# A change to a kernel

A Trainium2 kernel in raw Bass. Each change is traced through the code before it is run; then its result is given, and at the end why.

## The inputs

From the reference program:

~~~python
kernel_name = 'mk_adaln_d1_jaxref_r4_52f4b9'
_drawn_inputs = setup_inputs
def setup_inputs(seed: int=0):
    np.random.seed(seed)
    _w = jnp.asarray
    def _L0_attn_setup():
        import jax, jax.numpy as jnp
        import numpy as np
        EPS = 1e-15
        HEAD_DIM = 32
        PAD_VAL = 1.0
        key = jax.random.key(seed)
        k1, k2, k3, k4 = jax.random.split(key, 4)
        B, N, C = (2, 1024, 512)
        s = 1.0 / np.sqrt(C).astype(np.float32)
        x = jax.random.normal(k1, (B, N, C), jnp.float32)
        w_qkv = jax.random.normal(k2, (3 * C, C), jnp.float32) * s
        w_proj = jax.random.normal(k3, (C, C), jnp.float32) * s
        b_proj = jax.random.normal(k4, (C,), jnp.float32) * 0.01
        return {'x': x, 'w_qkv': w_qkv, 'w_proj': w_proj, 'b_proj': b_proj}
    _L0_attn_in = _L0_attn_setup()
    def _L0_ffn_setup():
        import jax, jax.numpy as jnp
        import numpy as np
        TOP_K = 2
        key = jax.random.key(seed)
        ks = jax.random.split(key, 4)
        G, S, F, E, H = (4, 512, 512, 8, 512)
        return {'x': jax.random.normal(ks[0], (G, S, F), dtype=jnp.float32), 'router_logits': jax.random.normal(ks[1], (F, E), dtype=jnp.float32) * 0.02, 'gating_einsum': jax.random.normal(ks[2], (E, 2, H, F), dtype=jnp.float32) * 0.02, 'linear': jax.random.normal(ks[3], (E, H, F), dtype=jnp.float32) * 0.02, 'per_expert_scale': jnp.ones((E,), dtype=jnp.float32), 'router_scale': jnp.ones((F,), dtype=jnp.float32)}
    _L0_ffn_in = _L0_ffn_setup()
    _L0_c = _w((lambda *s: np.random.randn(*s).astype(np.float32) * 0.05)(2, 512))
    _L0_wmod = _w((lambda *s: np.random.randn(*s).astype(np.float32) * 0.05)(512, 6 * 512) * 512 ** (-0.5))
    _d = {'L0_attn_x': _L0_attn_in['x'], 'L0_attn_w_qkv': _L0_attn_in['w_qkv'], 'L0_attn_w_proj': _L0_attn_in['w_proj'], 'L0_attn_b_proj': _L0_attn_in['b_proj'], 'L0_ffn_router_logits': _L0_ffn_in['router_logits'], 'L0_ffn_gating_einsum': _L0_ffn_in['gating_einsum'], 'L0_ffn_linear': _L0_ffn_in['linear'], 'L0_ffn_per_expert_scale': _L0_ffn_in['per_expert_scale'], 'L0_ffn_router_scale': _L0_ffn_in['router_scale'], 'L0_c': _L0_c, 'L0_wmod': _L0_wmod}
    _x0 = _d['L0_attn_x']
    _d['L0_attn_x'] = jax.random.normal(jax.random.fold_in(jax.random.key(seed), 1), (2, 4096, 512), dtype=_x0.dtype)
    del _x0
    return _d
def setup_inputs(seed=0):
    import zlib
    import numpy as np
    out = dict(_drawn_inputs(seed))
    spreads = {'L0_ffn_per_expert_scale': (1.0, 0.6), 'L0_ffn_router_scale': (1.0, 0.6)}
    factors = {'L0_attn_w_qkv': 8.0,
     'L0_attn_w_proj': 7.993,
     'L0_attn_b_proj': 8.0,
     'L0_ffn_router_logits': 6.807,
     'L0_ffn_gating_einsum': 5.853,
     'L0_ffn_linear': 5.858,
     'L0_c': 4.628,
     'L0_wmod': 4.646}
    for name, (base, spread) in spreads.items():
        noise = np.random.default_rng([zlib.crc32(name.encode()), seed]).standard_normal(out[name].shape)
        drawn = base * np.exp(spread * noise) if base else spread * noise
        out[name] = jnp.asarray(drawn.astype(out[name].dtype))
    for name, factor in factors.items():
        out[name] = (out[name] * factor).astype(out[name].dtype)
    return out
~~~

## The kernel

This version passes the check below. Parts that the changes do not touch are left out, as marked.

~~~python
from contextlib import ExitStack
import numpy as np
import concourse.bass as bass
from concourse import mybir
F32 = mybir.dt.float32
F32R = mybir.dt.float32r
BF16 = mybir.dt.bfloat16
I32 = mybir.dt.int32
U32 = mybir.dt.uint32
ALU = mybir.AluOpType
ACT = mybir.ActivationFunctionType
AX = mybir.AxisListType
P = 128
B, S, C = 2, 4096, 512
E, H = 8, 512
HEAD = 32
NT = B * S
FC = C // P
# ... lines 19 to 27 left out
EW = FC * 2 * H + (H // P) * C
DOWN = FC * 2 * H
QW = 1536
QPE = EW // QW
KQW = 2 * FC * C // 4
UNIT = 512
PER_PIECE = QW // UNIT
BLK = 32
NBLK = P // BLK
# ... lines 37 to 40 left out
ITEMS = (2 * NT + E * (P - 1)) // P
# ... lines 42 to 45 left out
PASSES = ((0, 0), (0, 1), (1, 0))
def at_least(eng, sem, value):
    if isinstance(value, int) and value <= 0:
        return
    eng.wait_ge(sem, value)
class Steps:
    def __init__(self, eng, sem, each):
        self.eng, self.sem, self.each = eng, sem, each
# ... lines 54 to 59 left out
    def after(self, name, wait=at_least):
        wait(self.eng, self.sem, self.base + self.at[name])
    def settle(self, wait=at_least):
        wait(self.eng, self.sem, self.base + self.n)
    def end(self, missing=0):
        assert self.n == self.each - missing, (self.n, self.each)
def build(nc, x, c_t, wmod, wqkv, wproj, b_proj, r_w, r_scale, pes, moe_w, out):
# ... lines 67 to 70 left out
    ad = nc.dram_tensor("act_rows", (P, H), F32, kind="Internal").ap()
    keep, ph1, ph2, ph3 = ExitStack(), ExitStack(), ExitStack(), ExitStack()
    def sb(stack, name, shape, dt, side=None):
        return stack.enter_context(nc.sbuf_tensor(name, shape, dt, side=side) if side else nc.sbuf_tensor(name, shape, dt))
    def sem(name):
        return keep.enter_context(nc.semaphore(name))
    bank = [keep.enter_context(nc.psum_tensor(f"bank{i}", [P, 512], F32)) for i in range(8)]
    ident = sb(keep, "ident", [P, P], F32)
    before = sb(keep, "before", [P, P], BF16)
# ... lines 80 to 85 left out
    item_no = sb(keep, "item_no", [P, ITEMS], F32)
# ... lines 87 to 99 left out
    tables = sb(keep, "tables", [P, 3, ITEMS], I32)
# ... lines 101 to 166 left out
    ixf = sb(ph2, "ixf", [P, 2, TPG], F32)
    mkb = sb(ph2, "mkb", [P, TPG, E], BF16)
    se, rse, rn, rng, rrn = (sb(ph2, f"sum_{i}", [P, TPG], F32) for i in range(5))
    dest = [sb(ph2, f"dest{i}", [P, 2, TPG], U32) for i in range(2)]
    cnt, ntl, cend = (sb(ph2, f"cnt_{i}", [P, E], F32) for i in range(3))
    cnti = sb(ph2, "cnti", [P, E], I32)
    ntli = sb(ph2, "ntli", [P, E], I32)
    it_e, it_r, it_t, it_k = (sb(ph2, f"it_{i}", [P, ITEMS], F32) for i in range(4))
    ph2.close()
    xrow = [sb(ph3, f"xrow{i}", [P, C], F32) for i in range(RING)]
    x_t = [sb(ph3, f"x_t_{k}", [P, C], F32R) for k in ("hi", "lo")]
    act_t = [sb(ph3, f"act_t_{k}", [P, H], F32R) for k in ("hi", "lo")]
    gact = sb(ph3, "gact", [P, H], F32)
    hact = sb(ph3, "hact", [P, H], F32)
    meta = [sb(ph3, f"meta{i}", [P, META], F32) for i in range(RING)]
    cur_w = sb(ph3, "cur_w", [P, 1], F32)
    cur_tok = [sb(ph3, f"cur_tok{i}", [P, 1], U32) for i in range(2)]
    in_b1 = sb(ph3, "in_b1", [P, 1], F32)
    in_b0 = sb(ph3, "in_b0", [P, 1], F32)
    gb0 = sb(ph3, "gb0", [P, C], F32)
    gbr = sb(ph3, "gbr", [P, C], F32)
    orow = [sb(ph3, f"orow{i}", [P, C], F32) for i in range(2)]
    arow = sb(ph3, "arow", [P, H], F32)
    sb(ph3, "spare", [P, C + RING * (ROW - C)], F32)
    wbuf = sb(ph3, "wbuf", [P, 2 * 2 * EW], F32R)
    def f32(ap):
        return ap.bitcast(F32)
    T_B, QK_B, ZK_B = bank[0:2], bank[2:4], bank[4:8]
# ... lines 195 to 201 stand in the diff
    s_qst, s_wst, s_zst = sem("q_stored"), sem("split_stored"), sem("zero_stored")
    s_passed = sem("waits_passed")
    s_id, s_vset, s_cexp, s_silu, s_modpe, s_modrow, s_colpe, s_col = (
        sem("ident_ready"), sem("vector_setup"), sem("c_exp_ready"), sem("silu_ready"), sem("mod_product"),
        sem("mod_row_ready"), sem("mod_col_turned"), sem("mod_col_ready"))
    s_gab = sem("gab_ready")
    s_hi, s_lo, s_elo = sem("split_hi"), sem("qkv_split_lo"), sem("expert_split_lo")
    s_var, s_seed, s_z, s_ln = sem("var_ready"), sem("rstd_seed"), sem("z_ready"), sem("ln1_step")
    s_T, s_hf, s_hhi, s_hlo = sem("z_turned"), sem("h_ready"), sem("h_hi_ready"), sem("h_lo_ready")
    s_q, s_qe = sem("q_done"), sem("q_taken")
    s_k, s_ke, s_klo, s_ksum1 = sem("k_done"), sem("k_taken"), sem("k_lo_ready"), sem("k_added")
    s_zhi, s_zlo, s_zk, s_zka = sem("z_hi_ready"), sem("z_lo_ready"), sem("zk_done"), sem("zk_added")
    s_vp, s_ksb, s_saks, s_hk = sem("v_proj_weights_loaded"), sem("key_sums_spread"), sem("sa_sums_ready"), sem("hk_ready")
    s_aln = sem("scalar_ln_step")
    s_prep, s_kvm, s_kvt, s_mp, s_mf, s_mhi, s_mlo, s_sel = (
        sem("prep_step"), sem("kv_ready"), sem("kv_done"), sem("kvp_done"),
        sem("kvp_ready"), sem("kvp_hi_ready"), sem("kvp_lo_ready"), sem("sel_ready"))
    s_q2, s_x2, s_x1st, s_ksum = sem("q_back"), sem("x_back"), sem("x1_stored"), sem("ksum_ready")
    s_den, s_dene, s_aden, s_rec0, s_recstep, s_rec, s_rechi, s_reclo, s_rb, s_on = (
        sem("den_done"), sem("den_taken"), sem("scalar_den_step"), sem("recip_seed"), sem("recip_step"), sem("recip_ready"),
        sem("recip_hi_ready"), sem("recip_lo_ready"), sem("recip_spread"), sem("on_ready"))
    s_onhi, s_onlo, s_y, s_xb, s_x1 = sem("on_hi_ready"), sem("on_lo_ready"), sem("proj_done"), sem("xb_ready"), sem("x1_ready")
    s_step2, s_var2, s_seed2, s_aln2 = sem("vector_step2"), sem("var2_ready"), sem("rstd2_seed"), sem("scalar_ln2_step")
    s_h2, s_sq, s_h2t, s_h2te = sem("h2_ready"), sem("sq_ready"), sem("h2_turned"), sem("h2t_ready")
    s_lgp, s_lgt, s_lg = sem("logits_done"), sem("logits_taken"), sem("logits_turned")
    s_var3, s_seed3, s_aln3, s_ex, s_dl = sem("rms_ready"), sem("rms_seed"), sem("scalar_rms_step"), sem("exp_ready"), sem("logits_less_max")
    s_mk, s_rank, s_ranku = sem("mask_ready"), sem("rank_done"), sem("rank_taken")
    s_rowm, s_free, s_dest = sem("row_numbers"), sem("rows_cleared"), sem("dest_ready")
# ... lines 230 to 233 left out
    s_g, s_u, s_ga, s_h, s_ht, s_hthi, s_htlo = sem("gate_done"), sem("up_done"), sem("gelu_ready"), sem("act_ready"), sem("act_turned"), sem("act_hi_ready"), sem("act_lo_ready")
    s_hst, s_ar = sem("act_stored"), sem("act_rows_loaded")
    s_o, s_cur, s_gb0, s_gbr, s_or, s_add = sem("down_done"), sem("cur_ready"), sem("gb0_ready"), sem("gb_rows_step"), sem("out_rows_ready"), sem("rows_added")
    def raw_loads(g, s, odd):
        return 6 * g + 6 if odd else 6 * g + (4, 8)[s]
    def wait_apart(eng, sem, value):
        at_least(eng, sem, value)
        if not isinstance(value, int):
            eng.sem_inc(s_passed, 1)
# ... lines 243 to 246 left out
    def run_groups1(eng, group1, between=None):
# ... lines 248 to 251 left out
        with eng.Fori(1, GPB // 2 - 1) as j:
# ... lines 253 to 256 left out
        with eng.Fori(GPB // 2, NG // 2 - 2) as j:
            group1(2 * j + 1, 1, 1)
            group1(2 * j + 2, 0, 1)
        for g in range(NG - 3, NG):
            group1(g, g % 2, 1)
    def batch_after(g, b):
        return (g + 1) // GPB if isinstance(g, int) else b
    def ends_batch(g):
        return isinstance(g, int) and g == GPB
    def run_groups2(eng, group2, before_last=None):
        for g in range(3):
            group2(g, g % 2)
        with eng.Fori(1, (NG - 4) // 2) as j:
            group2(2 * j + 1, 1)
            group2(2 * j + 2, 0)
        for g in range(NG - 3, NG):
            if before_last and g == NG - 1:
                before_last()
            group2(g, g % 2)
    def run_items(eng, item):
        for i in range(1, RING + 2):
            item(i, i % RING)
        with eng.Fori(1, (ITEMS - 3) // RING) as j:
            for u in range(RING):
                item(RING * j + 2 + u, (2 + u) % RING)
        item(ITEMS - 1, (ITEMS - 1) % RING)
    assert (ITEMS - 3) % RING == 0
    def batch_of(g):
        return g // GPB if isinstance(g, int) else (g >> 3) & 1
    assert GPB == 8
# ... lines 287 to 292 stand in the diff
        eng.wait_ge(s_qst, 16 * NG)
        eng.wait_ge(s_wst, 32 * E * QPE)
        eng.wait_ge(s_gab, B)
    def phase2_over(eng):
        for t in range(TPG):
            eng.wait_ge(s_scat[t], SCAT * NG)
        eng.wait_ge(s_pad0, 16)
        eng.wait_ge(s_x1st, 16 * NG)
        eng.wait_ge(s_zst, 32)
        eng.wait_ge(s_it, ITEM_STEPS)
    ITEM_STEPS = 5 + E - 1 + 11
    block = keep.enter_context(nc.Block())
    @block.sync
    def _(sp):
        sp.dma_start(c_sb[:, :], c_t).then_inc(s_c, 16)
        def load_wmod(m):
            if m in (2, 3, 5):
                sp.wait_ge(s_modpe, 3 if m == 5 else m - 1)
            sp.dma_start(mod_stage[m][:, :, :], wmod[:, m * C:(m + 1) * C].rearrange("(f p) n -> p f n", p=P)).then_inc(s_mod[m], 16)
        load_wmod(0)
        sp.dma_start(xg[:, :, :], group_rows(x, 0)).then_inc(s_x, 16)
        load_wmod(1)
        for f in range(FC):
            at_least(sp, s_lo, f - 1)
            sp.dma_start(raw[:, f % 2, 0:KQW], wqkv[:, f * KQW:(f + 1) * KQW]).then_inc(s_raw[f % 2], 16)
        def load_x1(g):
            sp.wait_ge(s_T, TPG * g)
            sp.wait_ge(s_zlo, TPG * g)
            sp.dma_start(xg[:, :, :], group_rows(x, g)).then_inc(s_x, 16)
        load_x1(1)
        def load_expert_raw(g, s, odd):
# ... lines 324 to 328 left out
            for kind in range(3):
# ... lines 330 to 333 left out
                for b in range(NBLK):
                    unit = 2 * FC + b if kind == 2 else 2 * b + kind
                    col = unit % PER_PIECE * UNIT
                    sp.dma_start(raw[b * BLK:(b + 1) * BLK, s, at:at + n * UNIT].rearrange("c (f n) -> c f n", f=n),
                                 moe_w[bass.ds((g - odd) * 2 * P + unit // PER_PIECE * P + f * BLK, n * BLK),
# ... lines 339 to 373 left out
        run_groups1(sp, group1, between=other_weights)
# ... lines 375 to 389 left out
        sp.dma_start(xs[E * CAP:E * CAP + P, :], padrow[:, :]).then_inc(s_zst, 16)
        def group2(g, par):
            more = has(g, 2)
            if more:
                load_q(g + 2, par)
            sp.wait_ge(s_x1, TPG * (g + 1))
            sp.dma_start(group_rows(out, g), x1[:, :, :]).then_inc(s_x1st, 16)
            if more:
                load_x(g + 2, par)
        def early_weights():
            sp.wait_ge(s_on, HG * NG)
            for q in range(EARLY):
                sp.wait_ge(s_x1, TPG * (NG - 1) + q)
                load_piece(sp, 0, 0, q)
        run_groups2(sp, group2, before_last=early_weights)
        for q in range(EARLY, QPE):
            load_piece(sp, 0, 0, q)
        phase2_over(sp)
        def load_rows(i, at):
            if not isinstance(i, int) or i >= RING:
                wait_apart(sp, s_xt, i - RING + 1)
                wait_apart(sp, s_cur, 2 * (i - RING + 1))
            r = sp.value_load(tables[0:1, 0, bass.ds(i, 1)], min_val=0, max_val=E * CAP)
            for b in range(NBLK):
                sp.dma_start(xrow[at][b * BLK:(b + 1) * BLK, :].rearrange("i (a n) -> i a n", a=NBLK),
                             xs[bass.ds(r, P), b * P:(b + 1) * P].rearrange("(a i) n -> i a n", a=NBLK)).then_inc(s_xr[at], 16)
            sp.dma_start(meta[at][:, :], xs[bass.ds(r, P), W_AT:W_AT + META]).then_inc(s_xr[at], 16)
        def turn_over_act(i):
# ... lines 418 to 428 stand in the diff
            load_rows(i, i)
        def step(i, at):
            turn_over_act(i - AHEAD)
            load_rows(i, at)
        step(AHEAD, AHEAD)
        with sp.Fori(0, (ITEMS - RING) // RING) as j:
            for u in range(RING):
                step(RING * (j + 1) + u, u)
        for i in range(ITEMS - ITEMS % RING, ITEMS):
            step(i, i % RING)
        for i in range(ITEMS - AHEAD, ITEMS):
            turn_over_act(i)
        sp.wait_ge(s_add, 16 * ITEMS)
    @block.gpsimd
    def _(pool):
        pool.memset(ident[:, :], 0.0).then_inc(s_id, 1)
        pool.memset(before[:, :], 1.0).then_inc(s_id, 1)
        pool.memset(ones[:, :], 1.0).then_inc(s_id, 1)
        pool.memset(headmask[:, :], 1.0).then_inc(s_id, 1)
        pool.memset(inhead[:, :, :], 1.0).then_inc(s_id, 1)
        pool.wait_ge(s_id, 5)
        pool.affine_select(out=ident[:, :], in_=ident[:, :], compare_op=ALU.not_equal, fill=1.0, base=0,
                           pattern=[[-1, P]], channel_multiplier=1).then_inc(s_id, 1)
        pool.affine_select(out=before[:, :], in_=before[:, :], compare_op=ALU.is_gt, fill=0.0, base=0,
                           pattern=[[1, P]], channel_multiplier=-1).then_inc(s_id, 1)
        blocks = headmask[:, :].rearrange("p (a n) -> p a n", n=HEAD)
        pool.affine_select(out=blocks, in_=blocks, compare_op=ALU.is_ge, fill=0.0, base=0,
                           pattern=[[-HEAD, P // HEAD], [0, HEAD]], channel_multiplier=1).then_inc(s_id, 1)
# ... lines 457 to 468 left out
        pool.iota(item_no[:, :], [[1, ITEMS]], base=0, channel_multiplier=0, allow_small_or_imprecise_dtypes=True).then_inc(s_id, 1)
        pool.iota(tok_no[:, :], [[P, TPG]], base=0, channel_multiplier=1, allow_small_or_imprecise_dtypes=True).then_inc(s_id, 1)
        pool.memset(ones_f[:, :], 1.0).then_inc(s_id, 1)
        def low_expert(g, s):
            pool.wait_ge(s_hi, FC + 2 * g + s + 1)
            pool.tensor_tensor(sp_hl[1][:, :], raw[:, s, :], f32(sp_hl[0][:, :]), ALU.subtract).then_inc(s_elo, 1)
        def low_z(g, t):
            pool.wait_ge(s_zhi, TPG * g + t + 1)
            pool.tensor_tensor(z_hl[1][:, t, :], xg[:, t, :], f32(z_hl[0][:, t, :]), ALU.subtract).then_inc(s_zlo, 1)
        def low_k(g, t):
            pool.wait_ge(s_ke, TPG * g + t + 1)
            pool.tensor_tensor(k_hl[t % 2][1][:, :], k_f[t % 2][:, :], f32(k_hl[t % 2][0][:, :]), ALU.subtract).then_inc(s_klo, 1)
# ... lines 481 to 535 left out
        def low_on(g, par, j):
            pool.wait_ge(s_onhi, HG * g + j + 1)
            pool.tensor_tensor(on[par][1][:, j, :], onf[j % 2][:, :], f32(on[par][0][:, j, :]), ALU.subtract).then_inc(s_onlo, 1)
# ... lines 539 to 592 left out
        pool.wait_ge(s_add, 16 * ITEMS)
    @block.scalar
    def _(act):
# ... lines 596 to 598 left out
        def split_hi(loads, half, dst, width=QW):
            act.wait_ge(s_raw[half], 16 * loads)
            act.activation(dst, raw[:, half, 0:width], ACT.Copy).then_inc(s_hi, 1)
# ... lines 602 to 612 left out
        def hi1(g, t, par):
            act.wait_ge(s_hf, TPG * g + t + 1)
            act.activation(h_t[par][0][:, :, t * P:(t + 1) * P], hf[t % 2][:, :, :], ACT.Copy).then_inc(s_hhi, 1)
        def high_z(g, t):
            act.wait_ge(s_z, TPG * g + t + 1)
            at_least(act, s_zk, TPG * (g - 1) + t + 1)
            act.activation(z_hl[0][:, t, :], xg[:, t, :], ACT.Copy).then_inc(s_zhi, 1)
# ... lines 620 to 633 left out
        def sa_sums(b, bc, tile):
            act.wait_ge(s_ksb, b + 1)
            for f in range(FC):
                at = f * B + b
                act.activation(tile[:, f, :], bc[:, :], ACT.Copy, scale=modcol[:, at:at + 1]).then_inc(s_saks, 1)
# ... lines 639 to 681 left out
        def kvp_hi(b, parts):
            for a in parts:
                act.wait_ge(s_mf, HG * b + a + 1)
                act.activation(kvp[0][:, b, a, :], kvp_f[b][a], ACT.Copy).then_inc(s_mhi, 1)
        def den_out(g):
# ... lines 687 to 689 left out
            act.activation(den[:, :], D_B[0:HEADS, :], ACT.Copy, bias=DEN_EPS).then_inc(s_dene, 1)
# ... lines 691 to 695 left out
        def rec_hi(g):
            act.wait_ge(s_rec, g + 1)
            at_least(act, s_rb, HG * g)
            act.activation(rec_hl[0][:, :], rec[:, :], ACT.Copy).then_inc(s_rechi, 1)
        def on_hi(g, par, j):
            act.wait_ge(s_on, HG * g + j + 1)
            at_least(act, s_y, TPG * (g - 1))
            act.activation(on[par][0][:, j, :], onf[j % 2][:, :], ACT.Copy).then_inc(s_onhi, 1)
        def seed2(g, half):
            h = slice(2 * half, 2 * half + 2)
            aln2.begin(2 * g + half)
            act.wait_ge(s_var2, 2 * g + half + 1)
# ... lines 708 to 717 left out
        def h2t_copy(g, t):
            act.wait_ge(s_h2t, TPG * g + t + 1)
            act.activation(h2t[:, t, :], H2_B[t % 2][:, :], ACT.Copy).then_inc(s_h2te, 1)
        def logits_out(g):
            act.wait_ge(s_lgp, g + 1)
            at_least(act, s_lg, g)
            act.activation(lg_t[:, :], D_B[0:E, :], ACT.Copy).then_inc(s_lgt, 1)
# ... lines 725 to 761 left out
                h2t_copy(g, 0)
                h2t_copy(g, 1)
            square(g, 2, par)
            square(g, 3, par)
            if not before_it:
                kvp_hi(1, range(HG))
        kvp_hi(0, range(HG))
        den_out(0)
        rec_hi(0)
        on_hi(0, 0, 0)
        on_hi(0, 0, 1)
        den_out(1)
        on_hi(0, 0, 2)
        on_hi(0, 0, 3)
        sa_sums(1, H2_B[0], h2t)
        run_groups2(act, group2)
        for t in range(2, TPG):
            h2t_copy(NG - 1, t)
        rms_seed(NG - 1)
        logits_out(NG - 1)
        exps(NG - 1)
        phase2_over(act)
        act.preload_act_table(ACT.Gelu_apprx_tanh)
        def x_hi(i, at):
            act.wait_ge(s_xt, i + 1)
            at_least(act, s_u, i)
            act.activation(x_t[0][:, :], XT_B[at % 2][:, :], ACT.Copy).then_inc(s_xthi, 1)
        def gelu(i):
            act.wait_ge(s_g, i + 1)
# ... lines 791 to 799 stand in the diff
        def next_weights(i):
            e = act.value_load(tables[0:1, 1, bass.ds(i, 1)], min_val=0, max_val=E - 1)
            of_e = act.value_load(tables[0:1, 2, bass.ds(i, 1)], min_val=0, max_val=ITEMS)
            with act.If(e > 0):
                with act.If(e < E - 1):
                    with act.If(of_e < 1):
                        wait_apart(act, s_w, 16 * QPE * (e + 1))
                        wait_apart(act, s_o, i)
                        nxt = act.value_load(tables[0:1, 1, bass.ds(i, 1)], min_val=0, max_val=E - 2) + 1
                        for q in range(QPE):
                            load_piece(act, nxt, nxt & 1, q)
        x_hi(0, 0)
        act.wait_ge(s_w, 16 * QPE)
        for q in range(QPE):
            load_piece(act, 1, 1, q)
# ... lines 815 to 820 stand in the diff
            if not isinstance(i, int) or i < ITEMS - 1:
# ... lines 822 to 827 stand in the diff
    def _(dve):
        tt, ts, stt = dve.tensor_tensor, dve.tensor_scalar, dve.scalar_tensor_tensor
        setup = Steps(dve, s_vset, 0)
        setup.begin(0)
        dve.wait_ge(s_c, 16)
        dve.wait_ge(s_cexp, 1)
        setup.did(ts(c_exp[:, :], c_exp[:, :], 1.0, None, ALU.add))
        setup.settle()
        setup.did(dve.reciprocal(c_exp[:, :], c_exp[:, :]))
        setup.settle()
        tt(silu_c[:, :], c_sb[:, :], c_exp[:, :], ALU.mult).then_inc(s_silu, 1)
        lns = Steps(dve, s_ln, 2 * TPG + 3)
        def stats1(g):
            lns.begin(g)
            dve.wait_ge(s_x, 16 * (g + 1))
            for t in range(TPG):
                lns.did(dve.bn_stats(st[:, t, :], xg[:, t, :]))
            lns.settle(wait_apart)
            for t in range(TPG):
                lns.did(dve.bn_aggr(mv[:, t, :], st[:, t, :]))
            lns.settle()
            ts(ve[:, :], mv[:, :, 1], LN_EPS, None, ALU.add).then_inc(s_var, 1)
            dve.wait_ge(s_seed, g + 1)
            newton(lns, y0[:, :], ve[:, :], nt1[:, :], nt2[:, :])
            for t in range(TPG):
                ts(xg[:, t, :], xg[:, t, :], mv[:, t, 0:1], nt2[:, t:t + 1], ALU.subtract, ALU.mult).then_inc(s_z, 1)
            lns.end()
        def newton(steps, y, v, a, res):
            steps.did(tt(a, y, y, ALU.mult))
# ... lines 857 to 869 left out
        def low_h(g, t, par):
            dve.wait_ge(s_hhi, TPG * g + t + 1)
            dve.wait_ge(s_hf, TPG * g + t + 1)
            tt(h_t[par][1][:, :, t * P:(t + 1) * P], hf[t % 2][:, :, :], f32(h_t[par][0][:, :, t * P:(t + 1) * P]), ALU.subtract).then_inc(s_hlo, 1)
        def mod_part(m):
# ... lines 875 to 880 left out
            else:
# ... lines 882 to 885 left out
                setup.did(tt(mod_row[:, m, :], src, mod_tmp[:, :], ALU.mult))
                setup.settle()
                stt(mod_row[:, m, :], mod_row[:, m, :], 0.25, mod_tmp[:, :], ALU.max, ALU.mult).then_inc(s_modrow, 1)
        def kq_lo(f):
            dve.wait_ge(s_hi, f + 1)
            dve.wait_ge(s_raw[f % 2], 16 * (f // 2 + 1))
            cols = slice(f * KQW, (f + 1) * KQW)
            tt(wq[1][:, cols], raw[:, f % 2, 0:KQW], f32(wq[0][:, cols]), ALU.subtract).then_inc(s_lo, 1)
# ... lines 894 to 911 left out
        def add_zk(g):
# ... lines 913 to 916 left out
            for f in range(FC):
                if first:
                    last = dve.tensor_copy(zk[:, f, :], ZK_B[f][:, :])
                else:
                    last = tt(zk[:, f, :], zk[:, f, :], ZK_B[f][:, :], ALU.add)
            last.then_inc(s_zka, 1)
        def keep_ksums(b, cols):
            dve.wait_ge(s_ksb, b + 1)
            tt(ksums[:, b, :, :], inhead[:, :, :], cols[:, 0:FC].unsqueeze(2).to_broadcast([P, FC, HEADS]), ALU.mult).then_inc(s_prep, 1)
# ... lines 926 to 931 left out
        def keep_kv(b, src):
            dve.wait_ge(s_kvt, b + 1)
            tt(kv[:, b, :].rearrange("p (a n) -> p a n", a=HG), src[:, :].rearrange("p (a n) -> p a n", a=HG),
               headmask[:, :].unsqueeze(1).to_broadcast([P, HG, P]), ALU.mult).then_inc(s_kvm, 1)
        def group1(g, par, b):
# ... lines 937 to 945 left out
            if not more:
                for s in range(2):
                    dve.wait_ge(s_hi, FC + 2 * g + s + 1)
                    tt(sp_hl[1][:, :], raw[:, s, :], f32(sp_hl[0][:, :]), ALU.subtract).then_inc(s_elo, 1)
# ... lines 950 to 978 left out
        def rec_lo(g):
            dve.wait_ge(s_rechi, g + 1)
            tt(rec_hl[1][:, :], rec[:, :], f32(rec_hl[0][:, :]), ALU.subtract).then_inc(s_reclo, 1)
        def divide(g, par, j):
            dve.wait_ge(s_rb, HG * g + j + 1)
            at_least(dve, s_onlo, HG * g + j - 1)
            tt(onf[j % 2][:, :], RB_B[j % 2][:, :], qb[par][:, j, :], ALU.mult).then_inc(s_on, 1)
        def kvp_of(b, a):
            dve.wait_ge(s_mp, HG * b + a + 1)
            tt(kvp_f[b][a], M_B[b][a][:, :], modbc[:, b, 0, :], ALU.mult).then_inc(s_mf, 1)
        def kvp_lo(b):
            for a in range(HG):
                dve.wait_ge(s_mhi, HG * b + a + 1)
                tt(kvp[1][:, b, a, :], kvp_f[b][a], f32(kvp[0][:, b, a, :]), ALU.subtract).then_inc(s_mlo, 1)
# ... lines 993 to 998 left out
        def residual(g, t, par):
# ... lines 1000 to 1003 left out
            tt(x1[:, t, :], Y_B[t % 2][:, :], xb[par][:, t, :], ALU.add).then_inc(s_x1, 1)
# ... lines 1005 to 1010 left out
        def halves(half):
            return slice(2 * half, 2 * half + 2)
        def var2(half):
            h = halves(half)
            turn.after(f"moments{2 * half + 1}")
            ts(ve2[:, h], mv2[:, h, 1], LN_EPS, None, ALU.add).then_inc(s_var2, 1)
        def seed_squared(g, half):
            h = halves(half)
            dve.wait_ge(s_seed2, 2 * g + half + 1)
            turn.did(tt(na2[:, h], y2[:, h], y2[:, h], ALU.mult), f"yy{half}")
        def seed_error(half):
            h = halves(half)
            turn.after(f"yy{half}")
            turn.did(stt(na2[:, h], na2[:, h], -0.5, ve2[:, h], ALU.mult, ALU.mult), f"vyy{half}")
        def rstd2_of(half):
            h = halves(half)
            turn.after(f"vyy{half}")
            turn.did(stt(rstd2[:, h], na2[:, h], 1.5, y2[:, h], ALU.add, ALU.mult), f"rstd{half}")
# ... lines 1029 to 1031 left out
        def centred(g, t):
# ... lines 1033 to 1035 left out
            turn.did(stt(lnt[t % 2][:, :], x1[:, t, :], mv2[:, t, 0:1], mod_row_of(g, 2), ALU.subtract, ALU.mult), f"centred{t}")
# ... lines 1037 to 1045 left out
        def rms_seed_squared(g):
            dve.wait_ge(s_seed3, g + 1)
            turn.did(tt(na3[:, :], y3[:, :], y3[:, :], ALU.mult), "yy_rms")
# ... lines 1049 to 1064 left out
        def less_max():
            turn.after("largest")
            tt(dl[:, :, :], lg[:, :, :], mx[:, :, 0:1].to_broadcast([P, TPG, E]), ALU.subtract).then_inc(s_dl, 1)
# ... lines 1068 to 1074 left out
        def one_hot():
            turn.after("two")
            turn.did(tt(oh[:, :, :, :], iota_e[:, :].unsqueeze(1).unsqueeze(1).to_broadcast([P, 2, TPG, E]),
                      ixf[:, :, :].unsqueeze(3).to_broadcast([P, 2, TPG, E]), ALU.is_equal), "one_hot")
        def mask():
            turn.after("one_hot")
            tt(mkb[:, :, :], oh[:, 0, :, :], oh[:, 1, :, :], ALU.add).then_inc(s_mk, 1)
# ... lines 1082 to 1084 left out
        def exp_chosen(g):
            dve.wait_ge(s_mk, g + 1)
            turn.did(tt(em[:, :, :], ex[:, :, :], mkb[:, :, :], ALU.mult), "exp_chosen")
# ... lines 1088 to 1090 left out
        def probs():
            turn.after("exp_sum_recip")
            turn.did(tt(ip[:, :, :], em[:, :, :], per_row(rse[:, :]), ALU.mult), "probs")
# ... lines 1094 to 1096 left out
        def scaled():
            turn.did(tt(wts[:, :, :], ip[:, :, :], per_expert(pes_bc[:, :]), ALU.mult), "scaled")
# ... lines 1099 to 1104 left out
        def weights(par):
            turn.after("renorm_recip")
            turn.did(tt(rows[par][:, :, W_AT:W_AT + E], wts[:, :, :], per_row(rrn[:, :]), ALU.mult), "weights")
        def places(g):
            dve.wait_ge(s_rank, g + 1)
            turn.did(tt(pos[:, :, :], R_B[:, TPG * E:2 * TPG * E].rearrange("p (t e) -> p t e", e=E), per_expert(next_row[:, :]), ALU.add), "places")
        def next_places():
            turn.after("places")
            tt(next_row[:, :], next_row[:, :], R_B[:, 2 * TPG * E:2 * TPG * E + E], ALU.add).then_inc(s_ranku, 1)
        def places_chosen():
            turn.after("places")
            turn.did(tt(chosen[:, :, :, :], pos[:, :, :].unsqueeze(1).to_broadcast([P, 2, TPG, E]), oh[:, :, :, :], ALU.mult), "chosen")
# ... lines 1117 to 1122 left out
        def group2(g, par):
# ... lines 1124 to 1210 left out
            if router and not last:
                weights(1 - par)
# ... lines 1213 to 1218 left out
            if router and last:
# ... lines 1220 to 1222 left out
                weights(1 - par)
# ... lines 1224 to 1236 left out
        tt(rw[:, :, :], rw[:, :, :], rscale[:, :].unsqueeze(2).to_broadcast([P, FC, E]), ALU.mult).then_inc(s_prep, 1)
# ... lines 1238 to 1243 left out
        def low_on(j):
            dve.wait_ge(s_onhi, j + 1)
            tt(on[0][1][:, j, :], onf[j % 2][:, :], f32(on[0][0][:, j, :]), ALU.subtract).then_inc(s_onlo, 1)
# ... lines 1247 to 1273 left out
        weights(1)
# ... lines 1275 to 1288 left out
        step(tt(cnt[:, :], next_row[:, :], list_at[:, :], ALU.subtract))
# ... lines 1290 to 1293 left out
        for e in range(1, E):
            step(tt(cend[:, e:e + 1], cend[:, e - 1:e], ntl[:, e:e + 1], ALU.add))
        lies = [h2t[:, 0:2, :].rearrange("p a n -> p (a n)")[:, 0:ITEMS * (E - 1)].rearrange("p (i e) -> p i e", e=E - 1),
                h2t[:, 2:4, :].rearrange("p a n -> p (a n)")[:, 0:ITEMS * (E - 1)].rearrange("p (i e) -> p i e", e=E - 1)]
        def all_experts(ap):
            return ap[:, 0:E - 1].unsqueeze(1).to_broadcast([P, ITEMS, E - 1])
        step(tt(lies[0], item_no[:, :].unsqueeze(2).to_broadcast([P, ITEMS, E - 1]), all_experts(cend[:, :]), ALU.is_ge))
        its.did(dve.tensor_reduce(it_e[:, :], lies[0], AX.X, ALU.add))
        step(tt(lies[1], lies[0], all_experts(ntl[:, :]), ALU.mult))
        step(dve.tensor_reduce(it_t[:, :], lies[1], AX.X, ALU.add))
        step(tt(it_k[:, :], item_no[:, :], it_t[:, :], ALU.subtract))
        step(ts(it_r[:, :], it_e[:, :], float(CAP), -float(E * CAP), ALU.mult, ALU.add))
        step(stt(it_r[:, :], it_k[:, :], float(P), it_r[:, :], ALU.mult, ALU.add))
        step(stt(it_r[:, :], item_no[:, :], cend[:, E - 1:E], it_r[:, :], ALU.is_lt, ALU.mult))
        step(ts(tables[:, 0, :], it_r[:, :], float(E * CAP), None, ALU.add))
        its.did(dve.tensor_copy(tables[:, 1, :], it_e[:, :]))
        its.did(dve.tensor_copy(tables[:, 2, :], it_k[:, :]))
        its.end()
        phase2_over(dve)
        def turn_x(i, at):
            dve.wait_ge(s_xr[at], 16 * (NBLK + 1) * ((i // RING if isinstance(i, int) else i >> 2) + 1))
            at_least(dve, s_xtlo, i - 1)
            dve.transpose(XT_B[at % 2][:, :].rearrange("c (f a i) -> c a f i", f=FC, a=NBLK),
                          xrow[at][:, :].rearrange("i (a f c) -> i a f c", a=NBLK, f=FC)).then_inc(s_xt, 1)
        def x_lo(i, at):
            dve.wait_ge(s_xthi, i + 1)
            at_least(dve, s_u, i)
            tt(x_t[1][:, :], XT_B[at % 2][:, :], f32(x_t[0][:, :]), ALU.subtract).then_inc(s_xtlo, 1)
        def glu(i):
            dve.wait_ge(s_u, i + 1)
# ... lines 1324 to 1337 stand in the diff
            e = dve.value_load(tables[0:1, 1, bass.ds(i, 1)], min_val=0, max_val=E - 1)
            at_least(dve, s_or, i)
            at_least(dve, s_add, 16 * (i - 1))
            gbs.did(dve.tensor_copy(cur_w[:, :], meta[at][:, bass.ds(e, 1)]))
            gbs.did(dve.tensor_copy(cur_tok[at % 2][:, :], meta[at][:, E:E + 1].bitcast(U32)))
            gbs.settle()
            ts(in_b0[:, :], cur_tok[at % 2][:, :], float(S), None, ALU.is_lt).then_inc(s_cur, 1)
            ts(in_b1[:, :], cur_tok[at % 2][:, :], float(S), None, ALU.is_ge).then_inc(s_cur, 1)
            dve.wait_ge(s_cur, 2 * (i + 1))
            dve.wait_ge(s_gb0, i + 1)
            gbs.did(stt(gbr[:, :], modbc[:, 1, 3, :], in_b1[:, 0:1], gb0[:, :], ALU.mult, ALU.add))
            dve.wait_ge(s_o, i + 1)
            gbs.settle()
            stt(orow[at % 2][:, :], O_B[:, :], cur_w[:, 0:1], gbr[:, :], ALU.mult, ALU.mult).then_inc(s_or, 1)
            gbs.end()
        turn_x(0, 0)
        x_lo(0, 0)
        turn_x(1, 1)
        glu(0)
        x_lo(1, 1)
# ... lines 1358 to 1372 stand in the diff
        mm = pe.matmul
        pe.wait_ge(s_silu, 1)
        def mod_part(m):
            pe.wait_ge(s_mod[m], 16)
            if m >= 4:
                pe.wait_ge(s_modrow, m - 1)
            for f in range(FC):
                last = mm(MOD_B[m][0:B, :], silu_c[:, f * B:(f + 1) * B], mod_stage[m][:, f, :], start=(f == 0), stop=(f == FC - 1))
            last.then_inc(s_modpe, 1)
        def turn(g, t):
            pe.wait_ge(s_z, TPG * g + t + 1)
            at_least(pe, s_hf, TPG * g + t - 1)
            for f in range(FC):
                last = pe.transpose(T_B[t % 2][:, f * P:(f + 1) * P], xg[:, t, f * P:(f + 1) * P], ident[:, :])
            last.then_inc(s_T, 1)
        mod_part(0)
        mod_part(1)
        pe.wait_ge(s_id, 6)
        turn(0, 0)
        turn(0, 1)
        pe.wait_ge(s_modrow, 2)
        for r in range(2 * FC):
            last = pe.transpose(ZK_B[0][:, r * B:(r + 1) * B], mod_row[:, r // FC, r % FC * P:(r % FC + 1) * P], ident[0:B, 0:B])
        last.then_inc(s_colpe, 1)
        turn(0, 2)
        turn(0, 3)
        def product(dst, parts, n, stationary, moving):
            k = 0
            for f in range(n):
                for a, b in PASSES[:parts]:
                    last = mm(dst, stationary(a, f), moving(b, f), start=(k == 0), stop=(k == parts * n - 1))
                    k += 1
            return last
        def k_product(g, t, par):
# ... lines 1407 to 1411 left out
            product(QK_B[t % 2][:, :], 3, FC, lambda a, f: h_t[par][a][:, f, t * P:(t + 1) * P],
                    lambda b, f: wq[b][:, f * C:(f + 1) * C]).then_inc(s_k, 1)
        def q_product(g, j, par):
# ... lines 1415 to 1420 left out
            product(dst[j % 2][:, :], 3, FC, lambda a, f: wq[a][:, (FC + f) * C + j * P:(FC + f) * C + (j + 1) * P],
                    lambda b, f: h_t[par][b][:, f, :]).then_inc(s_q, 1)
        def zk_product(g, t):
# ... lines 1424 to 1429 left out
            for f in range(FC):
                for a, b in PASSES:
                    last = mm(ZK_B[f][:, :], z_hl[a][:, t, f * P:(f + 1) * P], k_hl[t % 2][b][:, :],
                              start=(t == 0 and (a, b) == PASSES[0]), stop=(t == TPG - 1 and (a, b) == PASSES[-1]), skip_group_check=True)
            last.then_inc(s_zk, 1)
        def key_sums(b, bc, cols):
            pe.wait_ge(s_ksum1, TPG * GPB * (b + 1))
            mm(bc[:, :], ones_f[:, :], k_sum[:, :], start=True, stop=True)
            for a in range(FC):
                last = mm(cols[:, a:a + 1], k_sum[:, a * P:(a + 1) * P], ones_f[:, 0:1], start=True, stop=True)
            last.then_inc(s_ksb, 1)
        def values_keys(b, dst):
            pe.wait_ge(s_hk, FC * (b + 1))
            pe.wait_ge(s_vp, 32)
            for a in range(HG):
                cols = slice(a * P, (a + 1) * P)
                for f in range(FC):
                    last = mm(dst[:, cols], wv_f[:, f, cols], zk[:, f, cols], start=(f == 0), stop=(f == FC - 1))
# ... lines 1448 to 1493 left out
        def denominators(g, par, meanwhile=None):
# ... lines 1495 to 1498 left out
            for f in range(FC):
                if meanwhile and f == FC // 2:
                    meanwhile()
                last = mm(D_B[0:HEADS, :], ksum_now[:, f, :], qb[par][:, f, :], start=(f == 0), stop=(f == FC - 1))
            last.then_inc(s_den, 1)
        def spread(g, j):
# ... lines 1505 to 1508 left out
            for k in range(2):
                last = mm(RB_B[j % 2][:, :], sel[:, j * P:(j + 1) * P], rec_hl[k][:, :], start=(k == 0), stop=(k == 1))
            last.then_inc(s_rb, 1)
        def project_sums(b, a):
# ... lines 1513 to 1515 left out
            mm(M_B[b][a][:, :], kv[:, b, a * P:(a + 1) * P], wproj_f[:, a, :], start=True, stop=True).then_inc(s_mp, 1)
# ... lines 1517 to 1525 left out
        def rank(g):
            pe.wait_ge(s_mk, g + 1)
            for t in range(TPG):
                dst = R_B[:, (TPG + t) * E:(TPG + t + 1) * E]
                for s in range(t):
                    mm(dst, ones[:, :], mkb[:, s, :], start=(s == 0), stop=False)
                mm(dst, before[:, :], mkb[:, t, :], start=(t == 0), stop=True)
            for t in range(TPG):
                last = mm(R_B[:, 2 * TPG * E:2 * TPG * E + E], ones[:, :], mkb[:, t, :], start=(t == 0), stop=(t == TPG - 1))
            last.then_inc(s_rank, 1)
        def project(g, par, t):
# ... lines 1537 to 1540 left out
            product(Y_B[t % 2][:, :], 3, FC, lambda a, f: on[par][a][:, f, t * P:(t + 1) * P],
# ... lines 1542 to 1549 left out
        def logits_of(g, a, b):
# ... lines 1551 to 1553 left out
            for f in range(FC):
                last = mm(D_B[0:E, a * P:b * P], rw[:, f, :], h2t[:, a:b, f * P:(f + 1) * P], start=(f == 0), stop=(f == FC - 1))
# ... lines 1556 to 1593 left out
            if has(g, 2):
                denominators(g + 2, par, meanwhile=(lambda: rank(g - 1)) if before_it else None)
            elif before_it:
                rank(g - 1)
            if not before_it:
                project_sums(1, 3)
        run_groups2(pe, group2)
        half = TPG // 2
        for t in range(half):
            turn_h2(NG - 1, 1, t)
        logits_of(NG - 1, 0, half)
        for t in range(half, TPG):
            turn_h2(NG - 1, 1, t)
        logits_of(NG - 1, half, TPG).then_inc(s_lgp, 1)
        turn_logits(NG - 1)
        rank(NG - 1)
        phase2_over(pe)
        def expert_of(i):
            return pe.value_load(tables[0:1, 1, bass.ds(i, 1)], min_val=0, max_val=E - 1)
        def weights(e, at):
            base = pe.snap((e & 1) * (2 * EW), min_val=0, max_val=2 * EW)
            return lambda k, f: wbuf[:, bass.ds(base + (at(f) // QW * 2 * QW + k * QW + at(f) % QW), 512)]
        def gate(i, e):
            pe.wait_ge(s_xtlo, i + 1)
            pe.wait_ge(s_w, 16 * QPE * (e + 1))
            at_least(pe, s_ga, i)
            product(G_B[:, :], 3, FC, lambda a, f: x_t[a][:, f * P:(f + 1) * P], weights(e, lambda f: f * H)).then_inc(s_g, 1)
        def up(i, e):
# ... lines 1622 to 1630 stand in the diff
        def item(i, at):
            e, e_before = expert_of(i), expert_of(i - 1)
            gate(i, e)
            up(i, e)
            down(i - 1, e_before)
        run_items(pe, item)
        down(ITEMS - 1, expert_of(ITEMS - 1))
    ph3.close()
    keep.close()
def laid_out(i):
    def chunks(a):
        return np.ascontiguousarray(a.reshape(-1, P, a.shape[1]).transpose(1, 0, 2).reshape(P, -1))
    gate = i["L0_ffn_gating_einsum"].transpose(0, 3, 1, 2).reshape(E, C, 2 * H)
    experts = np.stack([np.concatenate([chunks(gate[e]), chunks(i["L0_ffn_linear"][e])], axis=1) for e in range(E)])
    experts = np.ascontiguousarray(experts.reshape(E, P, QPE, QW).transpose(0, 2, 1, 3).reshape(E * QPE * P, QW))
    return {
        "x": np.ascontiguousarray(i["L0_attn_x"].reshape(NT, C)),
        "c_t": chunks(i["L0_c"].T),
        "wmod": np.ascontiguousarray(i["L0_wmod"]),
        "wqkv": np.concatenate([chunks(i["L0_attn_w_qkv"][k * C:(k + 1) * C].T) for k in (1, 0, 2)], axis=1),
        "wproj": chunks(i["L0_attn_w_proj"].T),
        "b_proj": np.ascontiguousarray(i["L0_attn_b_proj"]),
        "r_w": chunks(i["L0_ffn_router_logits"]),
        "r_scale": chunks(i["L0_ffn_router_scale"].reshape(C, 1)),
        "pes": np.ascontiguousarray(i["L0_ffn_per_expert_scale"]),
        "moe_w": experts,
    }
def kernel(**inputs):
# ... lines 1659 to 1667 left out
~~~

## The check

Each version is built for the chip and then run in the instruction-level simulator with its race detector on. The run must end, and the outputs must be finite and agree with the reference within bounds. A version can fail by a data race, a semaphore race, a deadlock, NaN or inf, wrong values, a read of memory that it has not written, or a refusal by the build. The simulator fills memory that was never written with NaN and refuses most reads of bytes that still belong to an earlier tile.

## Change 1, to the kernel above

~~~diff
--- before.py
+++ after.py
@@ -195,7 +195,7 @@
     MOD_B = [*QK_B, *ZK_B[0:2], *ZK_B[0:2]]
     Y_B, H2_B, RB_B, D_B, R_B = bank[0:2], bank[2:4], bank[4:6], bank[6], bank[7]
     M_B = [bank[0:4], [*bank[2:4], bank[7], bank[2]]]
-    XT_B, HT_B, G_B, U_B, O_B = [bank[0], bank[5]], bank[1], bank[2], bank[3], bank[4]
+    XT_B, HT_B, G_B, U_B, O_B = [bank[0], bank[5]], [bank[1], bank[6]], bank[2], bank[3], bank[4]
     s_c, s_x, s_const = sem("c_loaded"), sem("x_loaded"), sem("const_loaded")
     s_raw, s_mod = [sem("raw_even"), sem("raw_odd")], [sem(f"wmod{m}_loaded") for m in range(6)]
     s_modst, s_modbc = sem("mod_stored"), sem("modbc_loaded")
@@ -287,6 +287,12 @@
     def load_piece(eng, e, half, q):
         eng.dma_start(f32(wbuf[:, bass.ds(half * 2 * EW + q * 2 * QW, 2 * QW)]),
                       wd[bass.ds((e * QPE + q) * P, P), :]).then_inc(s_w, 16)
+    def act_rows_back(eng, i, half):
+        wait_apart(eng, s_ht, 2 * i)
+        wait_apart(eng, s_hst, 16 * (i + 1))
+        for b in range(2 * half, 2 * half + 2):
+            eng.dma_start(arow[b * BLK:(b + 1) * BLK, :].rearrange("i (a n) -> i a n", a=NBLK),
+                          ad[:, b * P:(b + 1) * P].rearrange("(a i) n -> i a n", a=NBLK)).then_inc(s_ar, 16)
     def phase1_over(eng):
         eng.wait_ge(s_zk, TPG * NG)
         eng.wait_ge(s_ksum1, TPG * NG)
@@ -418,11 +424,7 @@
             wait_apart(sp, s_ar, 16 * NBLK * i)
             wait_apart(sp, s_h, i + 1)
             sp.dma_start(ad[:, :], hact[:, :]).then_inc(s_hst, 16)
-            wait_apart(sp, s_ht, i)
-            wait_apart(sp, s_hst, 16 * (i + 1))
-            for b in range(NBLK):
-                sp.dma_start(arow[b * BLK:(b + 1) * BLK, :].rearrange("i (a n) -> i a n", a=NBLK),
-                             ad[:, b * P:(b + 1) * P].rearrange("(a i) n -> i a n", a=NBLK)).then_inc(s_ar, 16)
+            act_rows_back(sp, i, 0)
         load_rows(0, 0)
         sp.wait_ge(s_pad, 16 * (E - 1))
         for i in range(1, AHEAD):
@@ -791,9 +793,11 @@
             at_least(act, s_h, i)
             act.activation(gact[:, :], G_B[:, :], ACT.Gelu_apprx_tanh).then_inc(s_ga, 1)
         def act_hi(i):
-            act.wait_ge(s_ht, i + 1)
-            at_least(act, s_o, i)
-            act.activation(act_t[0][:, :], HT_B[:, :], ACT.Copy).then_inc(s_hthi, 1)
+            for h in range(2):
+                cols = slice(h * 2 * P, (h + 1) * 2 * P)
+                act.wait_ge(s_ht, 2 * i + h + 1)
+                at_least(act, s_o, i)
+                act.activation(act_t[0][:, cols], HT_B[h][:, 0:2 * P], ACT.Copy).then_inc(s_hthi, 1)
         def gb_rows(i):
             act.wait_ge(s_cur, 2 * (i + 1))
             act.activation(gb0[:, :], modbc[:, 0, 3, :], ACT.Copy, scale=in_b0[:, 0:1]).then_inc(s_gb0, 1)
@@ -815,6 +819,7 @@
         gelu(0)
         x_hi(1, 1)
         def item(i, at):
+            act_rows_back(act, i - 1, 1)
             next_weights(i - 1)
             gelu(i)
             act_hi(i - 1)
@@ -822,6 +827,7 @@
                 x_hi(i + 1, at + 1)
             gb_rows(i - 1)
         run_items(act, item)
+        act_rows_back(act, ITEMS - 1, 1)
         act_hi(ITEMS - 1)
         gb_rows(ITEMS - 1)
     @block.vector
@@ -1324,14 +1330,15 @@
             dve.wait_ge(s_ga, i + 1)
             at_least(dve, s_hst, 16 * i)
             tt(hact[:, :], U_B[:, :], gact[:, :], ALU.mult).then_inc(s_h, 1)
-        def turn_act(i):
+        def turn_act(i, h):
             dve.wait_ge(s_ar, 16 * NBLK * (i + 1))
-            at_least(dve, s_htlo, i)
-            dve.transpose(HT_B[:, :].rearrange("c (f a i) -> c a f i", f=FC, a=NBLK),
-                          arow[:, :].rearrange("i (a f c) -> i a f c", a=NBLK, f=FC)).then_inc(s_ht, 1)
-        def act_lo(i):
-            dve.wait_ge(s_hthi, i + 1)
-            tt(act_t[1][:, :], HT_B[:, :], f32(act_t[0][:, :]), ALU.subtract).then_inc(s_htlo, 1)
+            at_least(dve, s_htlo, 2 * i)
+            dve.transpose(HT_B[h][:, 0:2 * P].rearrange("c (f a i) -> c a f i", f=2, a=NBLK),
+                          arow[:, :].rearrange("i (a f c) -> i a f c", a=NBLK, f=FC)[:, :, 2 * h:2 * h + 2, :]).then_inc(s_ht, 1)
+        def act_lo(i, h):
+            dve.wait_ge(s_hthi, 2 * i + h + 1)
+            cols = slice(h * 2 * P, (h + 1) * 2 * P)
+            tt(act_t[1][:, cols], HT_B[h][:, 0:2 * P], f32(act_t[0][:, cols]), ALU.subtract).then_inc(s_htlo, 1)
         gbs = Steps(dve, s_gbr, 3)
         def out_rows(i, at):
             gbs.begin(i)
@@ -1358,15 +1365,19 @@
         def item(i, at):
             if not isinstance(i, int) or i < ITEMS - 1:
                 turn_x(i + 1, (at + 1) % RING)
-            turn_act(i - 1)
-            act_lo(i - 1)
+            turn_act(i - 1, 0)
+            turn_act(i - 1, 1)
+            act_lo(i - 1, 0)
+            act_lo(i - 1, 1)
             glu(i)
             if not isinstance(i, int) or i < ITEMS - 1:
                 x_lo(i + 1, at + 1)
             out_rows(i - 1, (at - 1) % RING)
         run_items(dve, item)
-        turn_act(ITEMS - 1)
-        act_lo(ITEMS - 1)
+        turn_act(ITEMS - 1, 0)
+        turn_act(ITEMS - 1, 1)
+        act_lo(ITEMS - 1, 0)
+        act_lo(ITEMS - 1, 1)
         out_rows(ITEMS - 1, (ITEMS - 1) % RING)
     @block.tensor
     def _(pe):
@@ -1622,9 +1633,15 @@
             at_least(pe, s_h, i)
             product(U_B[:, :], 3, FC, lambda a, f: x_t[a][:, f * P:(f + 1) * P], weights(e, lambda f: FC * H + f * H)).then_inc(s_u, 1)
         def down(i, e):
-            pe.wait_ge(s_htlo, i + 1)
             at_least(pe, s_or, i)
-            product(O_B[:, :], 3, H // P, lambda a, f: act_t[a][:, f * P:(f + 1) * P], weights(e, lambda f: DOWN + f * C)).then_inc(s_o, 1)
+            moving = weights(e, lambda f: DOWN + f * C)
+            for f in range(H // P):
+                if f % 2 == 0:
+                    pe.wait_ge(s_htlo, 2 * i + f // 2 + 1)
+                for a, b in PASSES:
+                    last = mm(O_B[:, :], act_t[a][:, f * P:(f + 1) * P], moving(b, f),
+                              start=(f == 0 and (a, b) == PASSES[0]), stop=(f == H // P - 1 and (a, b) == PASSES[-1]))
+            last.then_inc(s_o, 1)
         e = expert_of(0)
         gate(0, e)
         up(0, e)
~~~

### Trace

1. The hunks, in order.
 - Banks: `HT_B` goes from `bank[1]` to `[bank[1], bank[6]]`.
 - New `act_rows_back(eng, i, half)`: waits `s_ht` 2i and `s_hst` 16(i+1), then issues two of the four `ad`→`arow` DMAs, each adding 16 to `s_ar`.
 - SP: `turn_over_act` issues half 0 only.
 - ACT: `act_hi` becomes two 256-column copies; half 1 of the row loads opens each `item` and precedes the last `act_hi`.
 - DVE: `turn_act` and `act_lo` take a half; both halves are called in loop and tail.
 - PE: `down` is written out, with one `s_htlo` wait per two chunks.

2. Counts per item: `s_ht` +2, `s_hthi` +2, `s_htlo` +2. `s_ar` stays at 4·16 = 64, now 32 from SP and 32 from ACT. `run_items` covers 1 to ITEMS-1, and ACT calls the helper with i-1, then with ITEMS-1, so every item 0..ITEMS-1 gets half 1 exactly once. SP covers the same items through `step` and its tail loop.

3. Can the shared `s_ar` reach 64(i+1) with bytes from the wrong item? The Trainium skill's DMA page warns that two in-flight DMAs sharing a semaphore can fill a partial count. For item 0, DVE waits 64, and only the four item-0 loads can precede it. Item-1 loads on either queue wait for `s_ht` 2, which the two item-0 turns produce after that wait. At item 7 the loads need `s_ht` 14, so item-6 turns have ended and `s_ar` was already 448; DVE waits 512, the sum of exactly four more full DMAs. At ITEMS-1 the relation is the same. No foreign increment can substitute.

4. Do the semaphore waits on other engines order against later increments? SP's `wait_apart(sp, s_ar, 16 * NBLK * i)` precedes store i, and ACT's increments for i need `s_hst` 16(i+1), hence that store. ACT's own wait on `s_hst` 16(i+1) precedes its half of `s_ar`; store i+1 needs `s_ar` 64(i+1). ACT's wait on `s_ht` 2i precedes turn i for the same reason. Each pair closes. `s_passed` was already raised by both SP and ACT through `wait_apart`, and no printed line waits on it.

5. DRAM scratch `ad`: is it overwritten while ACT's loads still read it? Store i+1 waits for `s_ar` 64(i+1), whose total contains ACT's two completions. `hact` is protected by `at_least(dve, s_hst, 16 * i)` as before. The read of `ad` follows full `s_hst` completion on both queues, which is the ordering the DMA page requires.

6. `arow`: half 0 writes partitions 0–63 (b = 0, 1), half 1 writes 64–127 (b = 2, 3). Both wait for 2i turns, so both reads of item i-1 are over. DVE reads after all four loads, so each quadrant is filled. At i = 0, ACT has passed `phase2_over` and waits for `s_hst` 16, so reused memory is also past its older use.

7. Transpose shape: the output is 256 = 2·4·32, viewed `c a f i` as 4×2×32. The input view has a=4, f=4, c=32 and is cut to f in {2h, 2h+1}, also 4×2×32. For f=3, h=1, the output lies at bank 6 columns 128–255, and `act_hi` puts it at `act_t` columns 384–511, formerly f=3's place. f=0 remains at 0–127. Both sides have a unit inner run of 32 fp32 values. The write is fp32 into PSUM by VectorE, a legal 4-byte write.

8. Bank collisions on 1 and 6? DVE writes bank 1, `s_ht`=2i+1, ACT reads bank 1 while DVE writes bank 6: different banks. ACT reads bank 6 only at 2i+2. DVE reads bank 1 after `s_hthi` 2i+1 and bank 6 after 2i+2. The next item's turns wait for `s_htlo` 2(i+1), which follows all four reads. Phase 3 uses banks 0, 5, 2, 3, 4 for the rest, so bank 6 is otherwise idle.

9. Bank 6 was `D_B`. Its last user is `logits_out(NG - 1)`, whose `s_lgt` feeds the turned logits and the routing chain; DVE then passes `phase2_over`, while `turn_act(0, ...)` additionally needs `s_ga`, produced by ACT after `logits_out`, through `s_h` and the store. The bank handover is ordered.

10. `act_t` reuse: both `act_hi` halves wait `s_o` i, so down(i-1) is complete. `act_lo` follows `s_hthi`, inheriting it. In down(i), f=0,1 read columns 0–255 after `s_htlo` 2i+1; f=2,3 read 256–511 after 2i+2. While PE reads the first half, ACT and DVE write only the second. At i=0 the thresholds are 1 and 2; at i=7 they are 15 and 16.

11. The accumulation: `start` holds only at f=0 with pass (0,0), `stop` only at f=3 with (1,0). This gives 12 matmuls in the same order as `product`, all full-width into bank 4, with no other PE work between. `moving(b, f)` matches the lambda's signature. `s_or` i still protects `O_B`, and one `s_o` increment follows the last matmul.

12. Does ACT's new blocking wait create a cycle? ACT item(1) wants `s_hst` 16: store 0 needs glu(0), which needs gelu(0) and up(0), both ahead of item(1). A middle trip, ACT item(7), wants store 6 and `s_ht` 12. Store 6 needs glu(6), in DVE item(6), fed by gelu(6) in ACT item(6), and x parts produced by `x_hi(6)` in item(5). `s_ht` 12 means turns of item 5, in DVE item(6), whose `s_ar` half came at the head of ACT item(6).

13. SP side of that wait: the value of `AHEAD` is left out, but the printed `step(AHEAD, AHEAD)` followed by a loop starting at RING gives RING-1 = 3. Before store 6 SP has passed `load_rows(8)`, needing `s_xt` 5 and `s_cur` 10, that is out_rows(4), in DVE item(5). Its `gb_rows(4)` is in ACT item(5), and down(4) in PE item(5). All lie behind ACT item(7). `next_weights(6)` wants `s_o` 6, down(5), whose `act_hi(5)` was in ACT item(6). The last trip follows the same pattern. No cycle.

14. Weighing: the riskiest new access is ACT's half of the row loads sharing `s_ar`, `ad` and `arow` with SP. It is closed by the full count of 64 per item together with `wait_apart(eng, s_ht, 2 * i)` and SP's `s_ar` wait before the next store. The split banks and columns line up. Remaining doubt is confined to untouched left-out lines and the builder's treatment of the sliced transpose. The forecast is a pass.

Verdict before the run: it passes the check (chance of passing: 87 in 100).

### Result

The version passed the check. It also gave the right result on a Trainium2 chip.

## Why change 1 passed

A near version failed with a data race:

~~~text
PsumBankConflict: PSUM bank conflict (core 0): Activation READ(bank1) and the earlier DVE WRITE(bank1) both use PSUM bank 1, partitions 0-31, and nothing orders them: the earlier instruction is DVE instruction #1799 and engine Activation is only synchronized with DVE instructions through #1798.
Prior Instruction I-8053 : DVE StreamTranspose wait:S[act_rows_loaded]>=64 out=[dt.float32@bank1_set+256:[[512, 128], [32, 4], [128, 2], [1, 32]]] in=[dt.float32@arow_set+64:[[512, 128], [128, 4], [1, 64]]]  update:S[act_turned]++1
[cut]
~~~

From that version to this one:

~~~diff
--- before.py
+++ after.py
@@ -196,5 +196,5 @@
     Y_B, H2_B, RB_B, D_B, R_B = bank[0:2], bank[2:4], bank[4:6], bank[6], bank[7]
     M_B = [bank[0:4], [*bank[2:4], bank[7], bank[2]]]
-    XT_B, HT_B, G_B, U_B, O_B = [bank[0], bank[5]], bank[1], bank[2], bank[3], bank[4]
+    XT_B, HT_B, G_B, U_B, O_B = [bank[0], bank[5]], [bank[1], bank[6]], bank[2], bank[3], bank[4]
     s_c, s_x, s_const = sem("c_loaded"), sem("x_loaded"), sem("const_loaded")
     s_raw, s_mod = [sem("raw_even"), sem("raw_odd")], [sem(f"wmod{m}_loaded") for m in range(6)]
@@ -798,5 +798,5 @@
                 act.wait_ge(s_ht, 2 * i + h + 1)
                 at_least(act, s_o, i)
-                act.activation(act_t[0][:, cols], HT_B[:, cols], ACT.Copy).then_inc(s_hthi, 1)
+                act.activation(act_t[0][:, cols], HT_B[h][:, 0:2 * P], ACT.Copy).then_inc(s_hthi, 1)
         def gb_rows(i):
             act.wait_ge(s_cur, 2 * (i + 1))
@@ -1334,10 +1334,10 @@
             dve.wait_ge(s_ar, 16 * NBLK * (i + 1))
             at_least(dve, s_htlo, 2 * i)
-            dve.transpose(HT_B[:, h * 2 * P:(h + 1) * 2 * P].rearrange("c (f a i) -> c a f i", f=2, a=NBLK),
+            dve.transpose(HT_B[h][:, 0:2 * P].rearrange("c (f a i) -> c a f i", f=2, a=NBLK),
                           arow[:, :].rearrange("i (a f c) -> i a f c", a=NBLK, f=FC)[:, :, 2 * h:2 * h + 2, :]).then_inc(s_ht, 1)
         def act_lo(i, h):
             dve.wait_ge(s_hthi, 2 * i + h + 1)
             cols = slice(h * 2 * P, (h + 1) * 2 * P)
-            tt(act_t[1][:, cols], HT_B[:, cols], f32(act_t[0][:, cols]), ALU.subtract).then_inc(s_htlo, 1)
+            tt(act_t[1][:, cols], HT_B[h][:, 0:2 * P], f32(act_t[0][:, cols]), ALU.subtract).then_inc(s_htlo, 1)
         gbs = Steps(dve, s_gbr, 3)
         def out_rows(i, at):
~~~

The place most easily broken is the overlap between DVE's second turn and ScalarE's first copy. `act_hi` for h=0 starts at `act.wait_ge(s_ht, 2 * i + h + 1)`, that is after one of the two turns, while DVE goes straight on to `turn_act(i, 1)`. What keeps this right is `HT_B` being `[bank[1], bank[6]]`: ScalarE reads bank 1 while DVE writes bank 6.

In the near version both halves lay in one bank, as `HT_B[:, cols]` and `HT_B[:, h * 2 * P:(h + 1) * 2 * P]`. Its message names exactly that pair: a StreamTranspose writing `bank1_set+256` (h=1, waiting for `s_ar` 64, so item 0) and a ScalarE read of bank 1, synchronized only through the DVE instruction before it. The columns are disjoint, but the PSUM page of the Trainium skill forbids two engines in one bank and quadrant at once, whichever bytes they touch. It reports collisions on trn2 for ScalarE and VectorE at disjoint columns.

The later reads are ordered too: bank 6 is read after `s_ht` 2i+2, `act_lo` waits for `s_hthi` 2i+h+1, and the next turns wait for `s_htlo` 2i of their own i. The old kernel used one transpose and one copy, so its single wait covered bank 1 whole.

The trace in hindsight. Step 8 decided it: it put the first copy in bank 1 beside the second turn in bank 6 and followed both banks round to the next item. Step 4 holds: "ACT's own wait on `s_hst` 16(i+1) precedes its half of `s_ar`" is true, and the store of i+1 needs all 64(i+1) of `s_ar`, so its conclusion stands. Step 13 took `AHEAD` = 3 by inference, since its definition is left out, and step 9 leaned on a routing chain partly left out. The pass settles, for the simulator, the doubt in step 14 about the sliced transpose, and the chip run gave the right result as well.

To carry over. When a PSUM hand-over between two engines is split into halves with a semaphore step each, check that the halves lie in different banks (or quadrants), or that the write of the second half waits for the read of the first, because disjoint columns of one bank still conflict when nothing orders the two accesses.
